# A change to a kernel

A Trainium2 kernel in raw Bass. Each change is traced through the code before it is run; then its result is given, and at the end why.

## The inputs

From the reference program:

~~~python
kernel_name = 'mk_adaln_d2_jaxref_r8_e24b9f'
~~~

The reference program's inputs, by name, type and shape:

~~~text
L0_attn_x: float32 [4, 1024, 128]
L0_attn_W_dq: float32 [32, 128]
L0_attn_W_uq: float32 [128, 32]
L0_attn_W_dkv: float32 [32, 128]
L0_attn_W_uk: float32 [128, 32]
L0_attn_W_uv: float32 [128, 32]
L0_attn_W_o: float32 [128, 128]
L0_ffn_weight: float32 [128, 128]
L0_ffn_bias: float32 [128]
L0_c: float32 [4, 128]
L0_wmod: float32 [128, 768]
L1_attn_wq: float32 [128, 128]
L1_attn_wk: float32 [128, 128]
L1_attn_wv: float32 [128, 128]
L1_attn_wo: float32 [128, 128]
L1_ffn_gamma: float32 [128]
L1_ffn_beta: float32 [128]
L1_ffn_w_q: float32 [2048, 128]
L1_ffn_keys: float32 [8, 32, 2, 128]
L1_ffn_key_in: float32 [1024, 128]
L1_ffn_key_out: float32 [1024, 128]
L1_c: float32 [4, 128]
L1_wmod: float32 [128, 768]
~~~

## The kernel

This version passes the check below. Parts that the changes do not touch are left out, as marked.

~~~python
from contextlib import ExitStack
import numpy as np
import concourse.bass as bass
from concourse import mybir
F32 = mybir.dt.float32
BF16 = mybir.dt.bfloat16
F16 = mybir.dt.float16
U32 = mybir.dt.uint32
U16 = mybir.dt.uint16
ALU = mybir.AluOpType
ACT = mybir.ActivationFunctionType
AX = mybir.AxisListType
P = 128
B, T, C = 4, 1024, 128
TOK = B * T
NT = TOK // P
TB = T // P
CH = 512
NCH = TOK // CH
NH, DH = 16, 8
# ... lines 21 to 29 left out
HS, NK, TOPK = 8, 32, 8
NE = NK * NK
MOD_LOADS = 3
EB = 16
EA = NE // EB
class Layout:
    pass
def bcast(ap, axis, n):
    v = ap.unsqueeze(axis)
    shape = list(v.shape)
    shape[axis] = n
    return v.broadcast_to(shape)
def setup(nc, ctx, d, k):
    def sb(name, shape, dt=F32):
        return ctx.enter_context(nc.sbuf_tensor(name, shape, dt))
    k.psum = ctx.enter_context(nc.psum_tensor("psum", [P, 8 * CH], F32))
    k.bank = [k.psum[:, i * CH:(i + 1) * CH] for i in range(8)]
    k.X = sb("X", [P, NT, C])
    k.mod_c = sb("mod_c", [P, 2, 6, B])
    k.gate = sb("gate", [P, B, C])
# ... lines 50 to 61 left out
    k.half = sb("half", [P, NT])
    k.rows = nc.dram_tensor("mod_rows_out", (2, B, 4, C), F32, kind="Internal").ap()
    k.qs = nc.dram_tensor("q_products", (PARTS * PARTS, C, TOK), BF16, kind="Internal").ap()
    k.ks = nc.dram_tensor("k_products", (PARTS * PARTS, C, TOK), BF16, kind="Internal").ap()
def setup_attention(nc, ctx, k):
    def sb(name, shape, dt=F32):
        return ctx.enter_context(nc.sbuf_tensor(name, shape, dt))
# ... lines 69 to 94 left out
def weights(nc, d, k):
    with ExitStack() as ctx:
        def sb(name, shape, dt=F32):
            return ctx.enter_context(nc.sbuf_tensor(name, shape, dt))
        def sem(name):
            return ctx.enter_context(nc.semaphore(name))
# ... lines 101 to 124 left out
        with nc.Block() as block:
# ... lines 126 to 185 left out
            def _(dve):
                count = [0]
                def link(ins):
                    count[0] += 1
                    ins.then_inc(chain, 1)
                    dve.wait_ge(chain, count[0])
# ... lines 192 to 255 left out
R = CH // P
# ... lines 257 to 270 left out
    at = 0
# ... lines 272 to 339 left out
JOB, READ = {}, []
# ... lines 341 to 352 left out
    at = (PARTS * PARTS - SIX) * DH if parity else KROWS
# ... lines 354 to 363 left out
        ins = nc.vector.bn_stats(k.stats[:, n, :], k.X[:, n, :])
    return ins
def moments(nc, k, link, b, var_ready, sign=1.0):
    at = slice(b * TB, (b + 1) * TB)
# ... lines 368 to 376 left out
    nc.vector.scalar_tensor_tensor(out=total, in0=square, scalar=0.25, in1=dev,
                                   op0=ALU.mult, op1=ALU.add).then_inc(var_ready, 1)
# ... lines 379 to 381 left out
def norm_root(nc, pool, k, var_ready, rstd_ready, batches=range(B)):
    for b in batches:
        at = slice(b * TB, (b + 1) * TB)
        pool.wait_ge(var_ready, b + 1)
        nc.gpsimd.tensor_tensor(k.rstd[:, at], k.tmp[:, 0, at], k.half[:, at], ALU.pow).then_inc(rstd_ready, 1)
# ... lines 387 to 393 left out
        self.engine, self.sem, self.count = engine, sem, 0
# ... lines 395 to 398 left out
def normalise(nc, dve, k, out, tile, rows=CH // P):
# ... lines 400 to 404 left out
def blocks(nc, d, k):
    BLK = 32
    NB = C // BLK
# ... lines 408 to 412 left out
    with ExitStack() as ctx:
        def sb(name, shape, dt=F32):
            return ctx.enter_context(nc.sbuf_tensor(name, shape, dt))
        def sem(name):
            return ctx.enter_context(nc.semaphore(name))
# ... lines 418 to 428 left out
        MAXROWS = PARTS * QH * TB
# ... lines 430 to 433 left out
        both = [sb(f"p_both{w}", [P, 2, CH]) for w in range(2)]
# ... lines 435 to 442 left out
        scale = sb("l_scale", [P, R, NB])
# ... lines 444 to 449 left out
        update = sb("l_update", [P, R, C])
# ... lines 451 to 483 left out
        stored = [sem(f"p_stored{w}") for w in range(2)]
# ... lines 485 to 526 left out
        with nc.Block() as block:
            @block.sync
            def _(sp):
                def load_experts():
# ... lines 531 to 535 left out
                    sp.dma_start(k.kin, d["L1_ffn_key_in"].rearrange("(a b) c -> a b c", b=EB)).then_inc(k.big_in, 16)
                    sp.dma_start(k.wq, d["L1_ffn_w_q"].rearrange("(s p) c -> p s c", p=P)).then_inc(k.big_in, 16)
                    for half in range(2):
                        sp.dma_start(k.key_out[half * EA:(half + 1) * EA, :, :],
                                     d["L1_ffn_key_out"].rearrange("(a b) c -> a b c", b=EB)).then_inc(k.big_in, 16)
                    sp.dma_start(k.w_f0[:, :], d["L0_ffn_weight"]).then_inc(k.late_in, 16)
                    sp.dma_start(k.bn_w[:, 0:1], d["L1_ffn_gamma"].rearrange("(c a) -> c a", a=1)).then_inc(k.late_in, 16)
                    sp.dma_start(k.bn_w[:, 1:2], d["L1_ffn_beta"].rearrange("(c a) -> c a", a=1)).then_inc(k.late_in, 16)
# ... lines 544 to 546 left out
                def spread_rows():
                    sp.wait_ge(rows_ready, 1)
                    sp.dma_start(k.rows.rearrange("l b j c -> b l j c"), k.rows_sb[:, :, :, :]).then_inc(rows_out, 16)
                    sp.wait_ge(rows_out, 16)
                    sp.dma_start(k.mod_t[:, :, :, :], bcast(k.rows[0], 0, P)).then_inc(k.mod_in, 16)
                    sp.dma_start(k.gate_y[:, :, :], bcast(k.rows[1, :, 0, :], 0, P)).then_inc(k.mod_in, 16)
                    sp.dma_start(k.gate[:, :, :], bcast(k.rows[1, :, 3, :], 0, P)).then_inc(k.mod_in, 16)
                def part_at(s, u):
                    return slice(s % B * T + u * CH, s % B * T + (u + 1) * CH)
                def store_first(u, w):
                    sp.wait_ge(lo_ready, 2 * u + w + 1)
# ... lines 558 to 560 left out
                def store_part(s, u, w):
                    n = CHUNKS * s + u
                    sp.wait_ge(lo_ready, 2 * n + w + 1)
# ... lines 564 to 569 left out
                def load(quad, sides):
                    if quad == 0:
                        sp.wait_ge(op_clear, OPS * (QH + QH // 2))
                        for w in range(2):
                            sp.wait_ge(stored_first[w], STORES * CHUNKS)
                    elif quad % NG == 0 or quad == 1:
                        for w in range(2):
                            sp.wait_ge(stored[w], STORES * CHUNKS * (quad // NG + 1))
                    if quad >= OPS:
                        sp.wait_ge(scored, NU * QH * (quad - OPS + 1))
# ... lines 580 to 583 left out
                for cycle in range(FIRST, LAST):
# ... lines 585 to 592 left out
                    if cycle == -LEAD:
# ... lines 594 to 601 left out
                        sp.dma_start(trig[:, :, :], d["trig"]).then_inc(trig_in, 16)
# ... lines 603 to 606 left out
            def _(pool):
# ... lines 608 to 620 left out
                def root(b, var, rstd, moved, count):
                    at = slice(b * TB, (b + 1) * TB)
                    pool.wait_ge(var, count)
                    nc.gpsimd.tensor_tensor(k.rstd[:, at], k.tmp[:, 0, at], k.half[:, at], ALU.pow).then_inc(rstd, 1)
                    pool.wait_ge(rstd, count)
                    nc.gpsimd.tensor_tensor(shift[:, at], k.mean[:, at], k.rstd[:, at], ALU.mult).then_inc(moved, 1)
                def rotated(s, u, w):
                    n = CHUNKS * (s - B) + u
                    pool.wait_ge(rot_ready, 2 * n + w + 1)
                    nc.gpsimd.tensor_tensor(both[w][:, 0, :], both[w][:, 0, :], both[w][:, 1, :],
                                            ALU.add).then_inc(sum_ready, 1)
# ... lines 632 to 641 left out
                def gate_linear(b):
# ... lines 643 to 648 left out
                    nc.gpsimd.tensor_tensor(weight_g[:, :], wd_t[:, :], k.mod_t[:, b, 3, :],
                                            ALU.mult).then_inc(l_gate, 1)
                def gate_out(b):
                    pool.wait_ge(ring_full, (JOB["y", b - 1, CHUNKS - 1] if b else JOB["linear", LINEARS - 1]) + 1)
                    nc.gpsimd.tensor_tensor(weight_g[:, :], k.w_o1[:, :], k.gate_y[:, b, :], ALU.mult).then_inc(y_gate, 1)
                def modulate(i, add):
                    b = linear_of(i)[0]
                    pool.wait_ge(l_mod if add else l_norm, 2 * i - 1 if add else i)
                    v = val[:, :, :]
                    nc.gpsimd.tensor_tensor(v, v, bcast(k.mod_t[:, b, 1 if add else 2, :], 1, R),
                                            ALU.add if add else ALU.mult).then_inc(l_mod, 1)
                def round_odd(i, back):
# ... lines 661 to 663 left out
                    nc.gpsimd.tensor_tensor(ro, ro if back else v, o,
                                            ALU.subtract if back else ALU.add).then_inc(l_round, 1)
                def add_bias(i):
# ... lines 667 to 669 left out
                    nc.gpsimd.tensor_tensor(x, x, bcast(bias_g[:, :], 1, R), ALU.add).then_inc(l_biased, 1)
                def add_linear(i):
# ... lines 672 to 675 left out
                    nc.gpsimd.tensor_tensor(x, x, update[:, :, :], ALU.add).then_inc(l_added, 1)
                def add_y(b, u):
                    x = k.X[:, b * TB + R * u:b * TB + R * (u + 1), :]
                    pool.wait_ge(ring_act, read_count("y", b, u))
                    nc.gpsimd.tensor_tensor(x, x, update[:, :, :], ALU.add).then_inc(y_added, 1)
                def bound_gates():
                    pool.wait_ge(e_taken, 2)
                    rows, gsign, gabs = k.rows_sb, k.gsign, k.gabs
                    for j in (0, 3):
                        nc.gpsimd.tensor_scalar(gsign[:, j // 3, :, :], rows[:, :, j, :], 0.0, 2.0, ALU.is_ge,
                                                ALU.mult).then_inc(rows_step, 1)
                    pool.wait_ge(rows_step, 2)
                    nc.gpsimd.tensor_scalar(gsign[:, :, :, :], gsign[:, :, :, :], -1.0, None,
                                            ALU.add).then_inc(rows_step, 1)
                    pool.wait_ge(rows_step, 3)
                    for j in (0, 3):
                        nc.gpsimd.tensor_tensor(gabs[:, j // 3, :, :], gsign[:, j // 3, :, :], rows[:, :, j, :],
                                                ALU.mult).then_inc(rows_step, 1)
                    pool.wait_ge(rows_step, 5)
                    nc.gpsimd.tensor_scalar(gabs[:, :, :, :], gabs[:, :, :, :], 0.25, None, ALU.max).then_inc(rows_step, 1)
                    nc.gpsimd.tensor_scalar(rows[:, :, 2, :], rows[:, :, 2, :], 1.0, None, ALU.add).then_inc(rows_step, 1)
                    pool.wait_ge(rows_step, 7)
                    for j in (0, 3):
                        ins = nc.gpsimd.tensor_tensor(rows[:, :, j, :], gsign[:, j // 3, :, :], gabs[:, j // 3, :, :],
# ... lines 700 to 716 left out
                def add_output(quad):
                    s, g = quad // NG, quad % NG
                    chans = slice(g * QH * DH, (g + 1) * QH * DH)
                    if quad == 0:
                        pool.wait_ge(k.mod_in, 16 * MOD_LOADS)
                    pool.wait_ge(ring_dve, read_count("out", quad))
                    y = Y[s % 2][:, :, chans]
                    x = k.X[:, s * TB:(s + 1) * TB, chans]
                    nc.gpsimd.tensor_tensor(y, y, bcast(k.mod_t[:, s, 0, chans], 1, TB), ALU.mult).then_inc(gated, 1)
                    pool.wait_ge(gated, quad + 1)
                    nc.gpsimd.tensor_tensor(x, x, y, ALU.add).then_inc(x_added, 1)
# ... lines 728 to 777 left out
            def _(dve):
                link = Chain(dve, chain)
# ... lines 780 to 790 left out
                def split_max(quad):
                    dve.wait_ge(ring_dve, read_count("form", quad, NF - 1))
                    all_max, two = neg_max[quad % 2], neg_two[quad % 2]
                    flat = all_max[:, :, :, :].rearrange("p b i t -> p b (i t)")
# ... lines 795 to 797 left out
                    nc.vector.tensor_copy(max_parts[:, :, 0, :], flat).then_inc(small, 1)
# ... lines 799 to 813 left out
                def divide(quad):
# ... lines 815 to 825 left out
                    nc.vector.tensor_tensor(dst.rearrange("p n (h c) -> p n h c", c=DH), view[:, :, :, 0:DH],
                                            bcast(recip[:, quad % 2, :, :], 3, DH), ALU.mult).then_inc(ring_dve, 1)
                def rotate(s, u, w):
# ... lines 829 to 832 left out
                    nc.vector.tensor_tensor(both[w][:, :, :], both[w][:, :, :], trig[:, :, u * CH:(u + 1) * CH],
                                            ALU.mult).then_inc(rot_ready, 1)
# ... lines 835 to 853 left out
                def linear_split(i):
# ... lines 855 to 857 left out
                    nc.vector.tensor_scalar(o, e, 1.0, ODD, ALU.max, ALU.mult).then_inc(l_odd, 1)
                    link(nc.vector.tensor_scalar(e, e, 1.0, MAGIC, ALU.max, ALU.mult))
                def linear_round(i, back):
# ... lines 861 to 867 left out
                    else:
                        nc.vector.tensor_tensor(r, v, e, ALU.add).then_inc(l_sum, 1)
# ... lines 870 to 874 left out
                def linear_out(i):
# ... lines 876 to 878 left out
                    nc.vector.tensor_tensor(r, r, bcast(size, 2, BLK), ALU.mult).then_inc(l_xd, 1)
# ... lines 880 to 930 left out
            def _(act):
                def exp(n):
# ... lines 933 to 936 left out
                    nc.scalar.activation(probs[:, n % PBUF, :], score[n % SCORES], ACT.Exp,
                                         scale=float(DH) ** -0.5).then_inc(exped, 1)
                def copy_out(quad, half):
                    act.wait_ge(summed, NU * quad + (NU if half else SHARED_UNIT + 1))
                    if quad and not half:
                        act.wait_ge(ring_full, JOB["out", quad - 1] + 1)
                    nc.scalar.activation(out_sb[:, half * CH:(half + 1) * CH], out_ps, ACT.Copy).then_inc(out_ready, 1)
                def store_max(quad):
                    act.wait_ge(ring_dve, read_count("max", quad))
                    for parity in range(2):
                        dst = qop[quad % OPS][max_rows(parity), parity * (QH // 2):(parity + 1) * (QH // 2), :]
                        half = MAXROWS // 2
                        act.dma_start(dst.rearrange("a i (t q) -> a (i t) q", q=P),
                                      max_t[parity * half:(parity + 1) * half, :]).then_inc(max_in, 16)
                def take_turned():
# ... lines 952 to 956 left out
                    nc.scalar.activation(k.rows_sb[:, 0, :, :], out_ps[0:B, :].rearrange("p (j c) -> p j c", c=C),
                                         ACT.Copy).then_inc(e_taken, 1)
                def take_products():
# ... lines 960 to 964 left out
                    nc.scalar.activation(k.rows_sb[:, 1, :, :], score[1][0:B, :].rearrange("p (j c) -> p j c", c=C),
                                         ACT.Copy).then_inc(e_taken, 1)
                def modulate(s, u):
# ... lines 968 to 971 left out
                    nc.scalar.activation(ht[:, :], ring(job, 0), ACT.Identity,
                                         bias=k.mod_c[:, s // B, 0, s % B:s % B + 1],
                                         scale=k.mod_c[:, s // B, 1, s % B:s % B + 1]).then_inc(ring_act, 1)
                def norm(dst, tile):
                    for j in range(R):
                        n = tile + j
                        last = nc.scalar.activation(dst[:, j, :], k.X[:, n, :], ACT.Identity, bias=shift[:, n:n + 1],
                                                    scale=k.rstd[:, n:n + 1])
# ... lines 980 to 992 left out
                def products(s, u, w):
# ... lines 994 to 997 left out
                    nc.scalar.activation(both[w][:, :, :], ring_pair(job), ACT.Copy).then_inc(ring_act, 1)
                def high_part(s, u, w):
# ... lines 1000 to 1004 left out
                    if n:
                        act.wait_ge(stored[w], STORES * n)
                    if 1 <= n <= CHUNKS:
                        act.wait_ge(stored_first[w], STORES * n)
                    nc.scalar.activation(parts[w][:, 0, :], whole(s, w), ACT.Copy).then_inc(hi_ready, 1)
                def mid_part(s, u, w):
                    n = CHUNKS * s + u
                    act.wait_ge(rest_ready, 2 * n + w + 1)
                    nc.scalar.activation(parts[w][:, 1, :], whole(s, w), ACT.Copy).then_inc(mid_ready, 1)
                def values(s, u):
# ... lines 1015 to 1018 left out
                    nc.scalar.activation(V[s % 2][:, tiles(u), :], ring(job, 0).rearrange("p (n c) -> p n c", c=C),
                                         ACT.Copy).then_inc(ring_act, 1)
                def linear_turned(i):
# ... lines 1022 to 1025 left out
                    if i:
                        nc.scalar.activation(turned[:, :], ring(job, 0), ACT.Copy).then_inc(ring_act, 1)
                    else:
                        nc.scalar.activation(wd_t[:, :], ring(job, 0)[:, 0:C], ACT.Copy).then_inc(ring_act, 1)
                def linear_update(i):
# ... lines 1031 to 1034 left out
                    nc.scalar.activation(update[:, :, :], ring(job, 0).rearrange("p (n c) -> p n c", c=C),
                                         ACT.Copy).then_inc(ring_act, 1)
                def y_update(b, u):
# ... lines 1038 to 1043 left out
                    nc.scalar.activation(update[:, :, :], ring(job, 0).rearrange("p (n c) -> p n c", c=C),
                                         ACT.Copy).then_inc(ring_act, 1)
                def y_turned(b, u):
# ... lines 1047 to 1051 left out
                    nc.scalar.activation(turned[:, :], ring(job, 0), ACT.Copy).then_inc(ring_act, 1)
# ... lines 1053 to 1100 left out
            def _(pe):
# ... lines 1102 to 1105 left out
                def mask(quad, i):
                    job = JOB["form", quad, i]
                    first = True
                    for pairs, t, k0, w, at in pieces(i):
                        for n in range(len(pairs) if k0 <= t * P < k0 + w else 0):
# ... lines 1111 to 1114 left out
                            first = False
# ... lines 1116 to 1129 left out
                def form_two(quad, i):
# ... lines 1131 to 1133 left out
                    first = mask(quad, i)
# ... lines 1135 to 1153 left out
                def scores(n):
# ... lines 1155 to 1160 left out
                    rows = score_rows(h)
# ... lines 1162 to 1306 left out
    both = np.stack([np.cos(ang), np.sin(ang)]).astype(np.float32)
    chan = np.tile(np.repeat(both, 2, axis=2), (1, 1, NH))
    return np.ascontiguousarray(chan.transpose(2, 0, 1))
def expert_input(nc, k, h3_t, affine):
    with ExitStack() as ctx:
        def sb(name, shape, dt=F32):
            return ctx.enter_context(nc.sbuf_tensor(name, shape, dt))
        def sem(name):
            return ctx.enter_context(nc.semaphore(name))
# ... lines 1316 to 1324 left out
        with nc.Block() as block:
            @block.vector
            def _(dve):
                link = Chain(dve, chain)
# ... lines 1329 to 1349 left out
                nc.vector.tensor_scalar(work[:, 0:1], mv[:, 1:2], EPS, None, ALU.add).then_inc(bn_var, 1)
# ... lines 1351 to 1355 left out
            def _(pool):
                norm_root(nc, pool, k, var_ready, rstd_ready)
                pool.wait_ge(bn_var, 1)
                nc.gpsimd.tensor_tensor(work[:, 1:2], work[:, 0:1], k.half[:, 0:1], ALU.pow).then_inc(bn_root, 1)
# ... lines 1360 to 1371 left out
            def _(act):
                def pair(it, first, last):
                    for u in range(2):
                        act.wait_ge(xt_ready, 2 * it + (u + 1))
                        act.sem_inc(held, 1)
                        nc.scalar.activation(h3_t[:, bass.ds((2 * it + u) * CH, CH)], k.bank[u], ACT.Identity,
                                             bias=k.mod_c[:, 1, 3, bass.ds(it, 1)],
                                             scale=k.mod_c[:, 1, 4, bass.ds(it, 1)]).then_inc(h_ready, 1)
                each(act, NCH // 2, pair)
PAIRS = [(0, 1, 8), (1, 2, 4), (2, 4, 2), (4, 8, 1)]
CAND = sum((i1 - i0) * n for i0, i1, n in PAIRS)
def experts(nc, d, k, h3_t, affine):
    R = CH // P
    LIST = R * HS
    ROWS = HS * TOPK
    PICKS = LIST * TOPK
    COLS = CH // 2
    PAIRS_OF_BANKS = 4
    BANKS = 2 * PAIRS_OF_BANKS
    SLOTS = P // PAIRS_OF_BANKS
    DOTS = 8
    DOT_ROWS = EB // DOTS
    SIDE = 4
    NEAR = 2
    STEPS = COLS // NEAR
    GROUPS_A, GROUPS_B = EA // SIDE, EB // SIDE
    SCALE = 1024.0
    ROUND = 1.5 * 2 ** 23 * EB
# ... lines 1400 to 1405 stand in the diff
    def note_turn(w):
        note("e", w)
        note("p", w)
    for n in range(R):
        note("sim", 0, n)
    for m in range(DOTS):
        note("dot", 0, m)
    for n in range(R):
        note("sim", 1, n)
    note_turn(0)
    for n in range(R):
        note("sim", 2, n)
    for w in range(NCH):
        if w + 1 < NCH:
            note_turn(w + 1)
            for m in range(DOTS):
                if w + 3 < NCH and m < R:
                    note("sim", w + 3, m)
                note("dot", w + 1, m)
    with ExitStack() as ctx:
        def sb(name, shape, dt=F32):
            return ctx.enter_context(nc.sbuf_tensor(name, shape, dt))
        def sem(name):
            return ctx.enter_context(nc.semaphore(name))
# ... lines 1430 to 1437 left out
        pick_side = sb("x_pick_side", [P, SIDE, PICKS], F16)
# ... lines 1439 to 1442 left out
        prob = sb("x_prob", [P, R, ROWS])
        prob16 = sb("x_prob16", [P, R, 2, ROWS], F16)
        bias = sb("x_bias", [P, SIDE])
        step_a = sb("x_step_a", [P, SIDE])
        e16 = sb("x_e16", [P, COLS], F16)
        p16 = sb("x_p16", [P, 2, STEPS, SIDE, NEAR], F16)
        rounded = sb("x_rounded", [P, COLS])
        a16 = sb("x_a16", [P, STEPS, SIDE, NEAR], F16)
        b16 = sb("x_b16", [P, COLS], F16)
        b16_side = sb("x_b16_side", [P, STEPS, SIDE, NEAR], F16)
        hot_a = sb("x_hot_a", [P, STEPS, EA, NEAR], F16)
# ... lines 1454 to 1459 stand in the diff
        act_made = sem("x_act_made")
        act_taken = sem("x_act_taken")
        sim_used = sem("x_sim_used")
        diff_ready = sem("x_diff_ready")
        exp_ready = sem("x_exp_ready")
        pick_ready = sem("x_pick_ready")
        pick_spread = sem("x_pick_spread")
        total_ready = sem("x_total_ready")
        prob_step = sem("x_prob_step")
        hit_ready = sem("x_hit_ready")
        prob_ready = sem("x_prob_ready")
        a_ready = sem("x_a_ready")
        b_ready = sem("x_b_ready")
        b_side = sem("x_b_side")
        hot_ready = sem("x_hot_ready")
        sum_made = sem("x_sum_made")
        g_made = sem("x_g_made")
        y_made = sem("x_y_made")
# ... lines 1478 to 1483 stand in the diff
            return table[:, :, SIDE * first:SIDE * last, :].rearrange("p x i c -> p x (i c)")
        def flat(table):
            return table.rearrange("p x i c -> p x (i c)")
        def act_bank(use):
# ... lines 1488 to 1503 stand in the diff
                    return t.rearrange("p (n h) t -> p n t h", n=R)
                def weigh_probs(w):
                    pool.wait_ge(total_ready, w + 1)
                    if w:
                        pool.wait_ge(act_made, act_uses["p", w - 1] + 1)
                    nc.gpsimd.tensor_tensor(prob[:, :, :].rearrange("p n (t h) -> p n t h", t=TOPK), by_pick(expd[:, :, :]),
                                            bcast(total[:, 2, :].rearrange("p (n h) -> p n h", n=R), 2, TOPK),
                                            ALU.mult).then_inc(prob_step, 1)
                    pool.wait_ge(prob_step, 2 * w + 1)
                    nc.gpsimd.tensor_copy(prob16[:, :, 0, :], prob[:, :, :]).then_inc(prob_step, 1)
                    pool.wait_ge(prob_step, 2 * w + 2)
                    nc.gpsimd.tensor_tensor(prob16[:, :, 1, :], prob[:, :, :], prob16[:, :, 0, :],
                                            ALU.subtract).then_inc(prob_ready, 1)
                def add_output(w):
                    pool.wait_ge(yg_ready, w + 1)
                    x = k.X[:, w * R:(w + 1) * R, :]
                    nc.gpsimd.tensor_tensor(x, x, yg[:, :, :], ALU.add).then_inc(x_ready, 1)
                weigh_probs(0)
                for w in range(NCH):
                    if w:
# ... lines 1524 to 1530 stand in the diff
                    if w:
                        act.wait_ge(act_made, act_uses["sim", w - 1, R - 1] + 1)
                    nc.scalar.activation(xb[:, :], h3_t[:, w * CH:(w + 1) * CH], ACT.Identity, bias=affine[:, 1:2],
                                         scale=affine[:, 0:1]).then_inc(xb_ready, 1)
                def take_similar(w, n):
                    use = act_uses["sim", w, n]
                    act.wait_ge(act_made, use + 1)
                    if w >= 2 and n == 0:
                        act.wait_ge(sim_used, w - 1)
                    nc.scalar.activation(sim[w % 2][:, n, :, :, :],
                                         act_bank(use).rearrange("p (s h k) -> p s h k", s=2, h=HS),
                                         ACT.Copy).then_inc(act_taken, 1)
                def gelu(w, m):
                    use = act_uses["dot", w, m]
                    act.wait_ge(act_made, use + 1)
                    nc.scalar.activation(gel[w % 2][:, DOT_ROWS * m:DOT_ROWS * (m + 1), :],
                                         act_bank(use).rearrange("p (b t) -> p b t", b=DOT_ROWS),
                                         ACT.Gelu).then_inc(act_taken, 1)
# ... lines 1549 to 1553 left out
                def spread_pick(w):
                    act.wait_ge(pick_ready, w + 1)
                    for i in range(SIDE):
# ... lines 1557 to 1559 left out
                def columns(w):
# ... lines 1561 to 1564 left out
                    nc.scalar.activation(e16[:, :], act_bank(use)[:, 0:COLS], ACT.Copy).then_inc(act_taken, 1)
                    use = act_uses["p", w]
                    act.wait_ge(act_made, use + 1)
                    if w:
                        act.wait_ge(hot_ready, w)
                    nc.scalar.activation(p16[:, :, :, :, :].rearrange("p u x i c -> p (u x) i c"),
                                         bcast(near(act_bank(use)), 2, SIDE),
                                         ACT.Copy).then_inc(act_taken, 1)
                def spread_b(w):
                    act.wait_ge(b_ready, w + 1)
                    if w:
                        act.wait_ge(hot_ready, w)
                    for i in range(SIDE):
                        ins = nc.scalar.activation(b16_side[:, :, i, :], near(b16[:, :]), ACT.Identity, bias=bias[:, i:i + 1])
                    ins.then_inc(b_side, 1)
# ... lines 1580 to 1583 left out
                for m in range(DOTS):
# ... lines 1585 to 1594 left out
                scale_input(3)
                spread_b(0)
                for w in range(NCH):
                    if w + 1 < NCH:
                        exp(w + 1)
                        spread_pick(w + 1)
                        columns(w + 1)
                        spread_b(w + 1)
                        for m in range(DOTS):
                            if w + 3 < NCH and m < R:
                                take_similar(w + 3, m)
# ... lines 1606 to 1611 stand in the diff
                def find_top(w, tiles):
                    for n in tiles:
                        dve.wait_ge(act_taken, act_uses["sim", w, n] + 1)
                        for side in range(2):
                            for h in range(HS):
                                ins = nc.vector.max(out=top[:, side, n * HS + h, :], in_=sim[w % 2][:, n, side, h, :])
                    link(ins)
                    for n in tiles:
                        for side in range(2):
                            for h in range(HS):
                                l = n * HS + h
# ... lines 1623 to 1625 left out
                def add_best(w):
                    at = 0
                    for i0, i1, wide in PAIRS:
                        dst = cand[:, :, at:at + (i1 - i0) * wide].rearrange("p l (i j) -> p l i j", j=wide)
                        ins = nc.vector.tensor_tensor(dst, bcast(top[:, 0, :, i0:i1], 3, wide),
                                                      bcast(top[:, 1, :, 0:wide], 2, i1 - i0), ALU.add)
                        at += (i1 - i0) * wide
                    link(ins)
                    for l in range(LIST):
                        ins = nc.vector.max(out=best[:, l, :], in_=cand[:, l, :])
                    link(ins)
# ... lines 1637 to 1644 left out
                def weigh_choice(w):
# ... lines 1646 to 1660 left out
                    for c in range(0, CAND, SIDE):
                        ins = nc.vector.tensor_scalar(hit[:, c:c + SIDE, :], pick_side[:, :, :], float(c), None,
                                                      ALU.is_equal)
                    link(ins)
                    ranks = hit[:, :, :].rearrange("p c (n t h) -> p (c n) t h", n=R, t=TOPK)
                    nc.vector.tensor_tensor(ranks, ranks,
                                            bcast(ecand[:, :, :].rearrange("p c (n h) -> p (c n) h", n=R), 2, TOPK),
                                            ALU.mult).then_inc(hit_ready, 1)
                    dve.wait_ge(exp_ready, w + 1)
                    link(nc.vector.tensor_reduce(total[:, 0, :], expd[:, :, :], AX.X, ALU.add))
                    link(nc.vector.tensor_scalar(total[:, 1, :], total[:, 0, :], 1.0 / SCALE, None, ALU.mult))
# ... lines 1672 to 1674 left out
                def gates(w, banks):
                    for m in banks:
                        if m == 0:
                            dve.wait_ge(act_taken, act_uses["dot", w, DOTS - 1] + 1)
                        dve.wait_ge(sum_made, BANKS * w + 2 * (m // 2 + 1))
                        mine = slice((m % 2) * P + slots_of(m).start, (m % 2) * P + slots_of(m).stop)
                        at = gel[w % 2][:, :, mine]
                        nc.vector.scalar_tensor_tensor(out=at, in0=sum_bank(w, m).rearrange("p (s b) -> p b s", b=EB),
                                                       scalar=1.0 / SCALE, in1=at, op0=ALU.mult,
                                                       op1=ALU.mult).then_inc(g_made, 1)
                def gate_output(w):
                    dve.wait_ge(y_made, w + 1)
                    if w:
                        dve.wait_ge(x_ready, w)
                    y = k.psum[:, Y_BANK * CH:(Y_BANK + 2) * CH].rearrange("p (q x) -> p q x", q=2)[:, :, 0:2 * C]
                    nc.vector.tensor_tensor(yg[:, :, :].rearrange("p (j q) c -> p q j c", j=2),
# ... lines 1691 to 1696 stand in the diff
                    nc.vector.tensor_tensor(a16[:, :, :, :], bcast(near(rounded[:, :]), 2, SIDE),
                                            bcast(bcast(step_a[:, :], 1, STEPS), 3, NEAR), ALU.subtract).then_inc(a_ready, 1)
                    dve.wait_ge(a_ready, w + 1)
                    if w:
                        dve.wait_ge(b_side, w)
                    nc.vector.tensor_tensor(near(b16[:, :]), near(e16[:, :]), a16[:, :, 0, :],
                                            ALU.subtract).then_inc(b_ready, 1)
                def hot_tables(w):
                    for g in range(GROUPS_A):
                        nc.vector.tensor_scalar(group(hot_a, g, g + 1), flat(a16[:, :, :, :]), float(EB * SIDE * g), None, ALU.is_equal)
                    dve.wait_ge(b_side, w + 1)
                    for g in range(GROUPS_B):
                        ins = nc.vector.tensor_scalar(group(wts[:, 0, :, :, :], g, g + 1), flat(b16_side[:, :, :, :]),
                                                      float(SIDE * g), None, ALU.is_equal)
                    link(ins)
                    dve.wait_ge(act_taken, act_uses["p", w] + 1)
                    for u in (1, 0):
                        out, hot = (wts[:, v, :, :, :].rearrange("p x (g i) c -> p x g (i c)", i=SIDE) for v in (u, 0))
                        ins = nc.vector.tensor_tensor(out, hot, bcast(flat(p16[:, u, :, :, :]), 2, GROUPS_B), ALU.mult)
                    ins.then_inc(hot_ready, 1)
                for i in range(SIDE):
                    nc.vector.memset(step_a[:, i:i + 1], ROUND + EB * i)
                    ins = nc.vector.memset(bias[:, i:i + 1], -float(i))
                link(ins)
                dve.sem_inc(bias_ready, 1)
                find_top(0, range(R)).then_inc(sim_used, 1)
                add_best(0)
                find_best()
                weigh_choice(0)
                find_top(1, range(0, R // 2))
                split_ids(0)
                hot_tables(0)
                find_top(1, range(R // 2, R)).then_inc(sim_used, 1)
                for w in range(NCH):
                    more = w + 1 < NCH
                    if w:
# ... lines 1733 to 1738 stand in the diff
                        weigh_choice(w + 1)
                    gates(w, range(BANKS // 2, BANKS))
                    if w + 2 < NCH:
# ... lines 1742 to 1751 stand in the diff
                    if use >= len(ACT_BANKS):
                        pe.wait_ge(act_taken, use - len(ACT_BANKS) + 1)
                def similar(w, n):
                    use = act_uses["sim", w, n]
                    if n == 0:
                        pe.wait_ge(xb_ready, w + 1)
                    free_for(use)
                    nc.tensor.matmul(act_bank(use), xb[:, n * P:(n + 1) * P], k.w_sim[:, :],
                                     start=True, stop=True).then_inc(act_made, 1)
                def dot(w, m):
                    use = act_uses["dot", w, m]
                    free_for(use)
                    tokens = h3_t[:, w * CH:(w + 1) * CH].rearrange("p (j q t) -> p q j t", j=2, q=2)
                    for i in range(DOT_ROWS):
                        for q in range(2):
                            ins = nc.tensor.matmul(act_bank(use)[q * EA:(q + 1) * EA, i * COLS:(i + 1) * COLS],
# ... lines 1768 to 1770 left out
                def turn_picks(w):
                    use = act_uses["e", w]
                    pe.wait_ge(hit_ready, w + 1)
                    free_for(use)
                    for q in range(2):
                        for c in range(CAND):
                            for j in range(2):
                                n = 2 * j + q
                                ins = nc.tensor.matmul(act_bank(use)[j * ROWS:(j + 1) * ROWS, q * P:(q + 1) * P],
                                                       hit[:, c, n * ROWS:(n + 1) * ROWS], k.identh[:, :],
                                                       start=(c == 0), stop=(c == CAND - 1))
                    ins.then_inc(act_made, 1)
                    use = act_uses["p", w]
                    pe.wait_ge(prob_ready, w + 1)
                    free_for(use)
                    for u in range(2):
                        for q in range(2):
                            for j in range(2):
                                at = u * COLS + q * P
                                ins = nc.tensor.matmul(act_bank(use)[j * ROWS:(j + 1) * ROWS, at:at + P],
# ... lines 1791 to 1793 left out
                def sums(w, pairs):
                    for pair in pairs:
                        if BANKS * w + 2 * pair >= len(SUM_BANKS):
                            pe.wait_ge(g_made, BANKS * w + 2 * pair + 2 - len(SUM_BANKS))
                        for s in range(SLOTS):
                            for u in range(2):
                                for q in range(2):
                                    for j in range(2):
                                        col = q * P + pair * SLOTS + s
                                        rows = slice(j * ROWS, (j + 1) * ROWS)
                                        ins = nc.tensor.matmul(
                                            sum_bank(w, 2 * pair + j)[q * EA:(q + 1) * EA, s * EB:(s + 1) * EB],
# ... lines 1806 to 1811 stand in the diff
                        pe.wait_ge(yg_ready, w)
                    for j in range(2):
# ... lines 1814 to 1822 stand in the diff
                for m in range(DOTS):
                    dot(0, m)
                for n in range(R):
                    similar(1, n)
                turn_picks(0)
                for n in range(R):
# ... lines 1829 to 1834 stand in the diff
                        turn_picks(w + 1)
                    output(w)
                    if more:
                        for m in range(DOTS):
                            if w + 3 < NCH and m < R:
                                similar(w + 3, m)
                            dot(w + 1, m)
def program(nc, d):
    with ExitStack() as ctx:
        k = Layout()
        setup(nc, ctx, d, k)
# ... lines 1846 to 1850 left out
        affine = ctx.enter_context(nc.sbuf_tensor("affine", [P, 2], F32))
# ... lines 1852 to 1864 left out
~~~

## The check

Each version is built for the chip and then run in the instruction-level simulator with its race detector on. The run must end, and the outputs must be finite and agree with the reference within bounds. A version can fail by a data race, a semaphore race, a deadlock, NaN or inf, wrong values, a read of memory that it has not written, or a refusal by the build. The simulator fills memory that was never written with NaN and refuses most reads of bytes that still belong to an earlier tile.

## Change 1, to the kernel above

~~~diff
--- before.py
+++ after.py
@@ -1400,6 +1400,10 @@
     SUM_BANKS = (0, 1, 2, 5)
     ACT_BANKS = (3, 4)
     Y_BANK = 6
+    LAST_W = NCH - 1
+    LAST_Y = ((Y_BANK, 1), (SUM_BANKS[2], SUM_BANKS[3] - SUM_BANKS[2]))
+    ROUNDS = 2 * PAIRS_OF_BANKS
+    FEW = P // ROUNDS
     act_uses = {}
     def note(*job):
         act_uses[job] = len(act_uses)
@@ -1454,6 +1458,7 @@
         wts = sb("x_wts", [P, 2, STEPS, EB, NEAR], F16)
         gel = [sb(f"x_gel{i}", [P, EB, COLS]) for i in range(2)]
         yg = sb("x_yg", [P, R, C])
+        high_sums = [sb(f"x_high_sums{i}", [P, EB, 2 * FEW]) for i in range(2)]
         chain = sem("x_chain")
         bias_ready = sem("x_bias_ready")
         xb_ready = sem("x_xb_ready")
@@ -1478,6 +1483,9 @@
         yg_ready = sem("x_yg_ready")
         x_ready = sem("x_x_ready")
         stored = sem("x_stored")
+        last_ready = sem("x_last_ready")
+        high_taken = sem("x_high_taken")
+        low_taken = sem("x_low_taken")
         def near(columns):
             return columns.rearrange("p (x c) -> p x c", c=NEAR)
         def group(table, first, last):
@@ -1488,16 +1496,25 @@
             return k.bank[ACT_BANKS[use % len(ACT_BANKS)]]
         def sum_bank(w, m):
             return k.bank[SUM_BANKS[(BANKS * w + m) % len(SUM_BANKS)]]
+        def round_banks(r):
+            first = ACT_BANKS[0] if r % 2 else SUM_BANKS[0]
+            return k.psum[:, first * CH:(first + 2) * CH]
+        def round_tables(r):
+            return round_banks(r).rearrange("p (x u b) -> p u b x", u=2, b=EB)
         def slots_of(m):
             return slice((m // 2) * SLOTS, (m // 2 + 1) * SLOTS)
         with nc.Block() as block:
             @block.sync
             def _(sp):
                 out = d["out"].rearrange("b (n p) c -> p (b n) c", p=P)
-                for w in range(NCH):
+                for w in range(LAST_W):
                     sp.wait_ge(x_ready, w + 1)
                     sp.dma_start(out[:, w * R:(w + 1) * R, :], k.X[:, w * R:(w + 1) * R, :]).then_inc(stored, 16)
-                sp.wait_ge(stored, 16 * NCH)
+                for j in range(2):
+                    sp.wait_ge(last_ready, j + 1)
+                    at = slice(LAST_W * R + 2 * j, LAST_W * R + 2 * j + 2)
+                    sp.dma_start(out[:, at, :], k.X[:, at, :]).then_inc(stored, 16)
+                sp.wait_ge(stored, 16 * (NCH + 1))
             @block.gpsimd
             def _(pool):
                 def by_pick(t):
@@ -1524,7 +1541,6 @@
                         add_output(w - 1)
                     if w + 1 < NCH:
                         weigh_probs(w + 1)
-                add_output(NCH - 1)
             @block.scalar
             def _(act):
                 def scale_input(w):
@@ -1606,6 +1622,12 @@
                             gelu(w + 1, m)
                         if w + 4 < NCH:
                             scale_input(w + 4)
+                for r in range(ROUNDS):
+                    act.wait_ge(sum_made, BANKS * LAST_W + 2 * (r + 1))
+                    if r >= 2:
+                        act.wait_ge(g_made, BANKS * LAST_W + r - 1)
+                    nc.scalar.activation(high_sums[r % 2][:, :, :], round_tables(r)[:, 0, :, :], ACT.Copy,
+                                         scale=1.0 / SCALE).then_inc(high_taken, 1)
             @block.vector
             def _(dve):
                 link = Chain(dve, chain)
@@ -1691,6 +1713,56 @@
                                             y.rearrange("p q (j c) -> p q j c", c=C),
                                             bcast(bcast(k.gate[:, w * CH // T, :], 1, 2), 1, 2),
                                             ALU.mult).then_inc(yg_ready, 1)
+                def last_gates():
+                    for r in range(ROUNDS):
+                        if r == 0:
+                            dve.wait_ge(act_taken, act_uses["dot", LAST_W, DOTS - 1] + 1)
+                        dve.wait_ge(sum_made, BANKS * LAST_W + 2 * (r + 1))
+                        dve.wait_ge(high_taken, r + 1)
+                        nc.vector.scalar_tensor_tensor(out=high_sums[r % 2][:, :, :], in0=round_tables(r)[:, 1, :, :],
+                                                       scalar=1.0 / SCALE, in1=high_sums[r % 2][:, :, :], op0=ALU.mult,
+                                                       op1=ALU.add).then_inc(low_taken, 1)
+                        dve.wait_ge(low_taken, r + 1)
+                        at = gel[LAST_W % 2][:, :, :].rearrange("p b (j t) -> p b j t", j=2)[:, :, :, FEW * r:FEW * (r + 1)]
+                        nc.vector.tensor_tensor(at, at, high_sums[r % 2][:, :, :].rearrange("p b (j s) -> p b j s", j=2), ALU.mult).then_inc(g_made, 1)
+                def last_output():
+                    for j in range(2):
+                        first, apart = LAST_Y[j]
+                        y = (k.psum[:, first * CH:(first + 2 * apart) * CH].rearrange("p (q x) -> p q x", q=2)
+                             [:, :, j * C:(j + 1) * C])
+                        dve.wait_ge(y_made, LAST_W + j + 1)
+                        if j == 0:
+                            dve.wait_ge(x_ready, LAST_W)
+                        half = yg[:, 2 * j:2 * j + 2, :]
+                        link(nc.vector.tensor_tensor(half, y,
+                                                     bcast(k.gate[:, LAST_W * CH // T, :], 1, 2), ALU.mult))
+                        x = k.X[:, LAST_W * R + 2 * j:LAST_W * R + 2 * j + 2, :]
+                        nc.vector.tensor_tensor(x, x, half, ALU.add).then_inc(last_ready, 1)
+                def last_tables():
+                    def halved(table):
+                        return table.rearrange("p (q h x) e -> p h q x e", q=2, h=2)
+                    for h in range(2):
+                        a = halved(flat(a16[:, :, :, :]))[:, h, :, :, :]
+                        for g in range(GROUPS_A):
+                            nc.vector.tensor_scalar(halved(group(hot_a, g, g + 1))[:, h, :, :, :], a, float(EB * SIDE * g), None,
+                                                    ALU.is_equal)
+                        if h == 0:
+                            dve.wait_ge(b_side, LAST_W + 1)
+                        b = halved(flat(b16_side[:, :, :, :]))[:, h, :, :, :]
+                        for g in range(GROUPS_B):
+                            ins = nc.vector.tensor_scalar(halved(group(wts[:, 0, :, :, :], g, g + 1))[:, h, :, :, :], b,
+                                                          float(SIDE * g), None, ALU.is_equal)
+                        link(ins)
+                        if h == 0:
+                            dve.wait_ge(act_taken, act_uses["p", LAST_W] + 1)
+                        for u in (1, 0):
+                            for q in range(2):
+                                steps = slice(q * STEPS // 2 + h * STEPS // 4, q * STEPS // 2 + (h + 1) * STEPS // 4)
+                                out, hot = (wts[:, v, steps, :, :].rearrange("p x (g i) c -> p x g (i c)", i=SIDE)
+                                            for v in (u, 0))
+                                ins = nc.vector.tensor_tensor(out, hot, bcast(flat(p16[:, u, steps, :, :]), 2, GROUPS_B),
+                                                              ALU.mult)
+                        ins.then_inc(hot_ready, 1)
                 def split_ids(w):
                     dve.wait_ge(act_taken, act_uses["e", w] + 1)
                     link(nc.vector.tensor_scalar(rounded[:, :], e16[:, :], 0.5 - EB / 2, ROUND, ALU.add, ALU.add))
@@ -1733,6 +1805,10 @@
                         gate_output(w - 1)
                     if more:
                         add_best(w + 1)
+                    if w == LAST_W:
+                        last_gates()
+                        last_output()
+                        break
                     gates(w, range(0, BANKS // 2))
                     if more:
                         find_best()
@@ -1742,10 +1818,12 @@
                         find_top(w + 2, range(0, R // 2))
                     if more:
                         split_ids(w + 1)
-                        hot_tables(w + 1)
+                        if w + 1 == LAST_W:
+                            last_tables()
+                        else:
+                            hot_tables(w + 1)
                     if w + 2 < NCH:
                         find_top(w + 2, range(R // 2, R)).then_inc(sim_used, 1)
-                gate_output(NCH - 1)
             @block.tensor
             def _(pe):
                 def free_for(use):
@@ -1806,6 +1884,29 @@
                                             hot_a[rows, col // NEAR, :, col % NEAR],
                                             wts[rows, u, col // NEAR, :, col % NEAR], start=(u == 0), stop=(u == 1))
                         ins.then_inc(sum_made, 2)
+                def last_sums():
+                    for r in range(ROUNDS):
+                        if r == 0:
+                            pe.wait_ge(hot_ready, LAST_W + 1)
+                        if r == ROUNDS // 2:
+                            pe.wait_ge(hot_ready, LAST_W + 2)
+                        if r == 0:
+                            pe.wait_ge(g_made, BANKS * LAST_W)
+                        elif r == 1:
+                            pe.wait_ge(act_taken, act_uses["dot", LAST_W, DOTS - 1] + 1)
+                        else:
+                            pe.wait_ge(low_taken, r - 1)
+                        banks = round_banks(r)
+                        for s in range(FEW):
+                            for q in range(2):
+                                for j in range(2):
+                                    col = q * P + r * FEW + s
+                                    rows = slice(j * ROWS, (j + 1) * ROWS)
+                                    ins = nc.tensor.matmul(
+                                        banks[q * EA:(q + 1) * EA, j * CH + 2 * EB * s:j * CH + 2 * EB * (s + 1)],
+                                        hot_a[rows, col // NEAR, :, col % NEAR],
+                                        wts[rows, :, col // NEAR, :, col % NEAR], start=True, stop=True)
+                        ins.then_inc(sum_made, 2)
                 def output(w):
                     pe.wait_ge(g_made, BANKS * (w + 1))
                     if w:
@@ -1814,9 +1915,12 @@
                         for b in range(EB):
                             for q in range(2):
                                 half = slice(q * EA, (q + 1) * EA)
-                                ins = nc.tensor.matmul(k.bank[Y_BANK + q][:, j * C:(j + 1) * C],
+                                bank = LAST_Y[j][0] + q * LAST_Y[j][1] if w == LAST_W else Y_BANK + q
+                                ins = nc.tensor.matmul(k.bank[bank][:, j * C:(j + 1) * C],
                                                        gel[w % 2][half, b, j * P:(j + 1) * P], k.key_out[half, b, :],
                                                        start=(b == 0), stop=(b == EB - 1))
+                        if w == LAST_W and j == 0:
+                            ins.then_inc(y_made, 1)
                     ins.then_inc(y_made, 1)
                 for n in range(R):
                     similar(0, n)
@@ -1829,6 +1933,10 @@
                     similar(2, n)
                 for w in range(NCH):
                     more = w + 1 < NCH
+                    if w == LAST_W:
+                        last_sums()
+                        output(w)
+                        break
                     pe.wait_ge(hot_ready, w + 1)
                     sums(w, range(0, PAIRS_OF_BANKS))
                     if more:
~~~

### Trace

1. The hunks, in order.
- Constants: `LAST_W = 7`, `LAST_Y = ((6,1),(2,3))`, `ROUNDS = 8`, `FEW = 16`.
- `high_sums`: two F32 buffers [128,16,32], 2048 B each per partition.
- Semaphores `last_ready`, `high_taken`, `low_taken`.
- `round_banks` / `round_tables`: banks 0,1 for even r and 3,4 for odd r.
- Sync: seven stores on `x_ready`, two half stores on `last_ready`, final wait 16*9.
- Pool: the last `add_output` is removed.
- ACT: eight copies from PSUM into `high_sums` after its loop.
- DVE: `last_gates`, `last_output`, `last_tables`; a `break` at w = 7; the final `gate_output` is removed.
- PE: `last_sums`; `output` takes its banks from `LAST_Y` and adds a `y_made`; a `break` at w = 7.

2. Layout of the split sums. The matmul writes `banks[q*EA.., j*CH + 2*EB*s : ...]`, 32 columns, from `wts[rows, :, col // NEAR, :, col % NEAR]`, which is [64, 2, 16] in the order u, b. The view "(x u b)" with u=2, b=16 over 1024 columns gives x = 32, and column x*32 + u*16 + b. For j=1, s=0 the column is 512, so x = 16 = j*16 + s. Writer and reader agree. The sizes are 32 and 32 elements. Every matmul has `start=True, stop=True`, so clearing `has_written` over the bank harms nothing: no open accumulation group exists there, and the bits rather than the data are cleared.

3. Row tiles. Could j=0 and j=1 (input partitions 0 and 64) meet in one PSUM bank, which the Trainium skill's PSUM page says raises a collision? Row tile j writes bank first+j only, while q chooses output partitions 0 or 64, a column tile. In `output`, row tile q writes 6+q for j=0 and 2 or 5 for j=1. No bank receives two row tiles at once.

4. PSUM reuse on PE.
- r=0 waits `g_made` >= 56. w = 0..6 give 8 each, so every read of banks 0,1,2,5 is over.
- r=1 waits `act_taken` for `("dot", 7, 7)`. In the printed note loop, w=6 notes turn 7 and then the dots of 7, so this is the last use and banks 3,4 are both empty.
- r=2 waits `low_taken` >= 1, the low read of round 0. That DVE instruction came after `high_taken` >= 1, so ACT's read of the same banks is also over.
- r=7 waits 6, covering round 5.

While PE fills round r+1, the readers of round r are in the other pair. ACT and DVE are kept apart inside a pair by `high_taken`.

5. `sum_made` counts. Through w=6 it holds 56; each round adds 2. ACT and DVE wait 56 + 2(r+1): 58 at r=0, 66 at r=4, 72 at r=7. These match.

6. `high_sums` ring. ACT writes buffer r%2; for r=2 it waits `g_made` >= 57, the multiply of round 0, the last reader of buffer 0. For r=7 it waits 62, the multiply of round 5. DVE's in-place add waits `high_taken` >= r+1, and its multiply waits `low_taken` >= r+1, so the same-engine read after write is fenced, as the VectorE page demands. First reads follow first writes.

7. Arithmetic of the gate. High is copied with 1/SCALE, low is multiplied by 1/SCALE and added, then multiplied onto `gel[1]`. Previously the two were accumulated in PSUM and scaled once; this is equal within rounding. The ScalarE page gives scale as part of every ACTIVATE. The add has only one PSUM input. `at` is [128,16,2,16] with columns j*128 + 16r + s, and the matmul uses col = q*128 + 16r + s with the same j. The old form used j*128 + 32*pair + s, so the mapping is kept. The eight rounds cover 128 columns per j.

8. `last_tables`: does the half split match the rounds? "(q h x)" has x = 32, so h=0 covers steps 0..31 and 64..95. Rounds 0..3 use columns q*128 + 0..63, which are steps q*64 + 0..31. Rounds 4..7 use q*64 + 32..63, which is h=1. The multiply slices start at q*64 + h*32 and are 32 long, the same set. All APs have three free dims at most: [128,2,32,8] for comparisons, [128,32,4,8] for products.

9. Could h=1 writes race with PE reads of h=0? PE starts on `hot_ready` >= 8. w=0..6 give 7 and h=0 gives the eighth; the ninth follows h=1, and PE waits 9 at r=4. DVE's h=1 writes touch steps 32..63 and 96..127 of `hot_a` and `wts`; PE reads only the others until r=4. The bytes are disjoint, though the strided regions interleave.

10. Inside one half, `link(ins)` fences the comparison tables before the products. u=1 reads plane 0 before u=0 rewrites it in place, for both q. The increment is on the last product, issued after all the others. The h=0 waits for `b_side` >= 8 and for the p use also cover h=1, since nothing rewrites those tables afterwards.

11. Could `last_tables` overwrite tables that `sums(6)` still reads? It follows `gates(6, range(4, 8))`, whose last wait is `sum_made` >= 56, after the last matmul of w=6. Closed. The ACT waits on `hot_ready` are at most 7 for w=7, so an extra increment misleads none of them.

12. `output(7)`. It waits `g_made` >= 64; the last gates add exactly eight. It waits `yg_ready` >= 7, and DVE's `gate_output(6)` runs before `last_gates`, so banks 6,7 are read out. Banks 2,5 have been free since `g_made` 56. `y_made` becomes 8 after j=0 and 9 after j=1, against DVE waits of 8 and 9.

13. `last_output` views. j=0: psum from bank 6 over two banks, columns 0..127 of each. j=1: columns 1024..4096, split by q into 1536 each, so q=1 begins at bank 5; columns 128..255 match `j*C`. DVE reads 6,7 while PE writes 2,5. Tiles 2j+q match the old "(j q)" order, and the gate is broadcast to [128,2,128].

14. `yg` and X. At j=0 DVE waits `x_ready` >= 7. Pool's remaining adds are w-1 = 0..6, seven increments, so the buffer is free. `link` fences `half` before the X add. Tiles 28..31 have no Pool add left, so each is added once. Sync waits `last_ready` 1 and 2, stores tiles 28,29 and 30,31, and waits 144 = 16*(7+2).

15. Is there a cycle? PE at w=6 finishes `output(6)` and the dots, then waits for `last_tables`, which DVE runs in its own w=6 trip. At w=7 DVE needs `y_made` 7, already issued. The rounds chain PE to ACT to DVE, and PE runs at most two rounds ahead. ACT reaches the rounds after its last gelu, which PE has fed. None closes on itself. The removed blocks took their own waits with them: `x_ready` 8 and `yg_ready` 8 have no printed waiter left.

16. Space grows by 4096 B per partition; the total cannot be formed, since allocations are left out.

17. Weighing. Counts, banks and layouts all agree. The riskiest new access is DVE's h=1 rewriting of `hot_a` and `wts` while PE reads the h=0 steps; it is closed by `if r == ROUNDS // 2: pe.wait_ge(hot_ready, LAST_W + 2)` and by the disjoint steps. The forecast is that the version passes, with unseen SBUF headroom as the main residual risk.

Verdict before the run: it passes the check (chance of passing: 88 in 100).

### Result

The version passed the check. It also gave the right result on a Trainium2 chip.

## Why change 1 passed

A near version failed with a data race:

~~~text
PsumBankConflict: PSUM bank conflict (core 0): DVE READ(psum) and the earlier PE WRITE(psum) both use PSUM bank 6, partitions 0-31, and nothing orders them: the earlier instruction is PE instruction #15484 and engine DVE is only synchronized with PE instructions through #15473.
Prior Instruction I-29817 :  PE Matmult out=[dt.float32@psum_set+3200:[[4096, 128], [1, 128]]] in=[dt.float32@key_out_set+640:[[2048, 64], [1, 128]], dt.float32@x_gel1_set+1408:[[4096, 64], [1, 128]]] start_tensor_calc=False stop_tensor_calc=False tile_size=(64, 128) tile_position=(0, 0) 
[cut]
~~~

From that version to this one:

~~~diff
--- before.py
+++ after.py
@@ -1402,4 +1402,5 @@
     Y_BANK = 6
     LAST_W = NCH - 1
+    LAST_Y = ((Y_BANK, 1), (SUM_BANKS[2], SUM_BANKS[3] - SUM_BANKS[2]))
     ROUNDS = 2 * PAIRS_OF_BANKS
     FEW = P // ROUNDS
@@ -1726,11 +1727,13 @@
                         nc.vector.tensor_tensor(at, at, high_sums[r % 2][:, :, :].rearrange("p b (j s) -> p b j s", j=2), ALU.mult).then_inc(g_made, 1)
                 def last_output():
-                    y = k.psum[:, Y_BANK * CH:(Y_BANK + 2) * CH].rearrange("p (q x) -> p q x", q=2)
                     for j in range(2):
+                        first, apart = LAST_Y[j]
+                        y = (k.psum[:, first * CH:(first + 2 * apart) * CH].rearrange("p (q x) -> p q x", q=2)
+                             [:, :, j * C:(j + 1) * C])
                         dve.wait_ge(y_made, LAST_W + j + 1)
                         if j == 0:
                             dve.wait_ge(x_ready, LAST_W)
                         half = yg[:, 2 * j:2 * j + 2, :]
-                        link(nc.vector.tensor_tensor(half, y[:, :, j * C:(j + 1) * C],
+                        link(nc.vector.tensor_tensor(half, y,
                                                      bcast(k.gate[:, LAST_W * CH // T, :], 1, 2), ALU.mult))
                         x = k.X[:, LAST_W * R + 2 * j:LAST_W * R + 2 * j + 2, :]
@@ -1913,5 +1916,6 @@
                             for q in range(2):
                                 half = slice(q * EA, (q + 1) * EA)
-                                ins = nc.tensor.matmul(k.bank[Y_BANK + q][:, j * C:(j + 1) * C],
+                                bank = LAST_Y[j][0] + q * LAST_Y[j][1] if w == LAST_W else Y_BANK + q
+                                ins = nc.tensor.matmul(k.bank[bank][:, j * C:(j + 1) * C],
                                                        gel[w % 2][half, b, j * P:(j + 1) * P], k.key_out[half, b, :],
                                                        start=(b == 0), stop=(b == EB - 1))
~~~

The version most easily breaks where `last_output` reads the j = 0 half while PE already accumulates j = 1. The j = 0 `y_made` increment releases DVE, and nothing makes PE wait for that read. Safety therefore rests on separate banks: `LAST_Y = ((Y_BANK, 1), (SUM_BANKS[2], SUM_BANKS[3] - SUM_BANKS[2]))` puts j = 0 in banks 6 and 7, and j = 1 in 2 and 5. The latter were released by `g_made` at 56, and the last rounds use 0, 1, 3 and 4.

The near version kept `k.bank[Y_BANK + q]` for both halves. Its message fits exactly: offset 3200 = 6*512 + 128, so bank 6, columns 128 to 255, j = 1, q = 0. The `gel` offset 1408 = 5*256 + 128 and the `key_out` offset 640 = 5*128 both give b = 5. PE #15484 is the eleventh matmul after #15473, which fits #15473 being the last j = 0 matmul, the one carrying the increment. The part of the message printed here does not show the DVE instruction; it is likely the j = 0 gate multiply.

The columns were disjoint, yet the rule is per bank and 32-partition quadrant. The message applies it, and the Trainium skill's PSUM page states it for the chip. In the kernel before the change, one `y_made` followed both halves, and PE waited on `yg_ready` before the next output.

The trace in hindsight. The forecast was right. Step 13 decided it: "DVE reads 6,7 while PE writes 2,5", with step 12 showing banks 2 and 5 free since `g_made` 56. Step 17 ranked the h = 1 table writes as the riskiest access, and those close as said, by the wait for 9 and disjoint steps; the near version's fault lay in the access of step 13 instead. The space total of step 16 rested on left-out allocations, and the build settles it: the added 4096 bytes fit. The gelu order in step 15 used partly left-out lines; the passing run shows no hang. The chip result was right as well.

To carry over. When a completion signal is split so that a reader starts on the first half while PE writes the second, check that the two halves lie in different PSUM banks or quadrants, or are ordered by a wait; disjoint columns of one bank are not enough.
